# A change to a kernel

A Trainium2 kernel in raw Bass. Each change is traced through the code before it is run; then its result is given, and at the end why.

## The inputs

From the reference program:

~~~python
kernel_name = 'mk_conv_attn_hybrid_d2_conv_nchw512_r4_4f50d7'
~~~

The reference program's inputs, by name, type and shape:

~~~text
x: float32 [2, 128, 16, 16]
L0_conv_log_A: float32 [16]
L0_conv_dt_w: float32 [16]
L0_conv_dt_b: float32 [1]
L0_conv_ln_w: float32 [16, 16]
L0_conv_ln_b: float32 [16, 16]
L1_attn_Wh: float32 [128, 128]
L1_attn_bh: float32 [128]
L1_attn_Wl: float32 [128, 128]
L1_attn_bl: float32 [128]
L1_attn_Wg: float32 [128, 128]
L1_attn_bg: float32 [128]
L1_attn_Wm: float32 [128, 128]
L1_attn_bm: float32 [128]
L1_ffn_W: float32 [8, 128, 128]
~~~

## The kernel

This version passes the check below. Parts that the changes do not touch are left out, as marked.

~~~python
from contextlib import ExitStack
import concourse.bass as bass
from concourse import mybir
ALU = mybir.AluOpType
ACT = mybir.ActivationFunctionType
AX_X = mybir.AxisListType.X
F32 = mybir.dt.float32
def conv_attn_hybrid_kernel(
    nc: bass.Bass,
    x: bass.AP,
    small_params: bass.AP,
    attn_weights: bass.AP,
    W_experts: bass.AP,
    out: bass.AP,
):
    B, C, H, W = x.shape
    P = nc.NUM_PARTITIONS
    N = H * W
    TILES = N // P
    ROWS = P // W
    E = W_experts.shape[1]
    GROUP = C // 32
    BINS = [-1.5, -1.0, -0.5, 0.0, 0.5, 1.0, 1.5]
    EPS = 1e-5
    WARM = [12, 10, 4, 8, 3]
    SOFTPLUS_LINEAR = 40.0
    assert C == P and N % P == 0 and P % W == 0 and E == len(BINS) + 1
    with ExitStack() as ctx:
        def sb(name, shape):
            return ctx.enter_context(nc.sbuf_tensor(name, shape, F32))
        def bank(name):
            return ctx.enter_context(nc.psum_tensor(name, [P, 512], F32))
        def sem(name):
            return ctx.enter_context(nc.semaphore(name))
        turn = sb("turn", [P, P + ROWS])
        identity = turn[:, 0:P]
        row_mask = turn[:, P:P + ROWS]
        group_mean = sb("group_mean", [P, P])
        bins = sb("bins", [P, len(BINS)])
        params = sb("params", [P, 2 * TILES + 5 + H + C])
        ln_col = params[:, 0:2 * TILES]
        bh_col, bl_col, bg_col, dt_w_col, dt_b_col = [params[:, 2 * TILES + i:2 * TILES + i + 1] for i in range(5)]
        log_A_row = params[:, 2 * TILES + 5:2 * TILES + 5 + H]
        bm_row = params[:, 2 * TILES + 5 + H:2 * TILES + 5 + H + C]
        ln_w_col = [ln_col[:, j:j + 1] for j in range(TILES)]
        ln_b_col = [ln_col[:, TILES + j:TILES + j + 1] for j in range(TILES)]
        ln_dt = sb("ln_dt", [P, 2 * TILES])
        A_row = sb("A_row", [P, H])
        attn_w = sb("attn_w", [P, 4, C])
        wh, wl, wg, wm = [attn_w[:, i, :] for i in range(4)]
        experts = sb("experts", [P, E, C])
        x_sb = sb("x_sb", [P, B, N])
        partial = sb("partial", [P, B, 6])
        moments = sb("moments", [P, B, 3])
# ... lines 55 to 60 left out
        row_log = sb("row_log", [P, B])
        row_scale = sb("row_scale", [P, B])
        xhat = sb("xhat", [P, B, N])
        x_proj = sb("x_proj", [P, B, N])
        x_row = sb("x_row", [P, B, H])
        x_centred = sb("x_centred", [P, B, H])
        dt_bias = sb("dt_bias", [P, H])
        dt = sb("dt", [P, B, H])
# ... lines 69 to 75 left out
        scanned = sb("scanned", [P, B, TILES, C])
        tok = sb("tok", [P, B, TILES, C])
# ... lines 78 to 88 left out
        probsT = sb("probsT", [P, B, TILES, TILES, P])
        values = sb("values", [P, B, TILES, C])
# ... lines 91 to 100 left out
        vT = sb("vT", [P, B, N])
        v_picked = sb("v_picked", [P, B, E, N])
        out_sb = sb("out_sb", [P, B, N])
        warm_operand = ctx.enter_context(nc.sbuf_tensor("warm_operand", [P, 512], mybir.dt.bfloat16))
        banks = [bank(f"bank{i}") for i in range(8)]
        group_ps = banks[0][:, 0:2 * B].rearrange("p (b s) -> p b s", s=2)
        ln_dt_ps = banks[6][:, 0:TILES * (P + ROWS)].rearrange("p (j k) -> p j k", j=TILES)
        dt_bias_ps = banks[6][:, TILES * (P + ROWS):TILES * (P + ROWS) + H]
        xhatT_ps = [[banks[(1, 2, 0, 7)[TILES * b + j]][:, 0:C] for j in range(TILES)] for b in range(B)]
        decayT_ps = [banks[3 + b][:, 0:TILES * C].rearrange("p (j c) -> p j c", j=TILES) for b in range(B)]
        xT_ps = banks[5][:, :].rearrange("p (b j c) -> p b j c", b=B, j=TILES)
        def token_tiles(b, n):
            return banks[4 * b + n][:, 0:N].rearrange("p (i c) -> p i c", i=TILES)
        uT_ps = [banks[4 * b][:, 0:N] for b in range(B)]
# ... lines 115 to 119 left out
        values_ps = [token_tiles(b, 3) for b in range(B)]
        probsT_ps = [[token_tiles(b, 2 + i) for i in range(TILES)] for b in range(B)]
# ... lines 122 to 126 left out
        params_loaded = sem("params_loaded")
# ... lines 128 to 131 left out
        identity_ready = sem("identity_ready")
# ... lines 133 to 135 left out
        row_mask_ready = sem("row_mask_ready")
        bins_ready = sem("bins_ready")
        ln_dt_ready = sem("ln_dt_ready")
        warm_operand_ready = sem("warm_operand_ready")
        ln_dt_spread = sem("ln_dt_spread")
        xT_ready = sem("xT_ready")
        group_summed = sem("group_summed")
        xhatT_ready = sem("xhatT_ready")
# ... lines 144 to 150 left out
        values_projected = sem("values_projected")
        probs_turned = sem("probs_turned")
        attended = sem("attended")
        v_turned = sem("v_turned")
        bins_spread = sem("bins_spread")
        experts_done = sem("experts_done")
        x_proj_ready = sem("x_proj_ready")
        x_row_ready = sem("x_row_ready")
        x_centred_ready = sem("x_centred_ready")
        dt_bias_ready = sem("dt_bias_ready")
        dt_ready = sem("dt_ready")
        partial_ready = sem("partial_ready")
        mean_var_ready = sem("mean_var_ready")
        moments_ready = sem("moments_ready")
# ... lines 165 to 170 left out
        xhat_ready = sem("xhat_ready")
# ... lines 172 to 203 left out
        values_ready = sem("values_ready")
        probsT_ready = [sem(f"probsT_ready{i}") for i in range(TILES)]
# ... lines 206 to 213 left out
        def _(sp):
            for b in range(B):
                sp.dma_start(x_sb[:, b, :], x_dram[b]).then_inc(x_loaded[b], 16)
            sp.dma_start(params[:, :], small_params).then_inc(params_loaded, 16)
            sp.dma_start(attn_w[:, :, :], attn_weights).then_inc(attn_w_loaded, 16)
            sp.dma_start(experts[:, :, :], W_experts).then_inc(experts_loaded, 16)
            for b in range(B):
                sp.wait_ge(out_ready, b + 1)
                sp.dma_start(out_dram[b], out_sb[:, b, :]).then_inc(out_stored, 16)
            sp.wait_ge(out_stored, 16 * B)
        @block.gpsimd
        def _(pool):
            nc.gpsimd.memset(identity, 0.0).then_inc(pool_filled, 1)
            nc.gpsimd.memset(group_mean[:, :], 1.0 / GROUP).then_inc(pool_filled, 1)
            nc.gpsimd.memset(row_mask, 1.0).then_inc(pool_filled, 1)
            pool.wait_ge(pool_filled, 3)
            nc.gpsimd.affine_select(out=identity, in_=identity, compare_op=ALU.not_equal, fill=1.0,
                                    base=0, pattern=[[-1, P]], channel_multiplier=1).then_inc(identity_ready, 1)
            grouped = group_mean[:, :].rearrange("p (g k) -> p g k", k=GROUP)
            nc.gpsimd.affine_select(out=grouped, in_=grouped, compare_op=ALU.is_ge, fill=0.0, base=0,
                                    pattern=[[-GROUP, P // GROUP], [0, GROUP]],
                                    channel_multiplier=1).then_inc(group_half_cut, 1)
            pool.wait_ge(group_half_cut, 1)
            nc.gpsimd.affine_select(out=grouped, in_=grouped, compare_op=ALU.is_ge, fill=0.0, base=GROUP - 1,
                                    pattern=[[GROUP, P // GROUP], [0, GROUP]],
                                    channel_multiplier=-1).then_inc(group_mean_ready, 1)
            nc.gpsimd.affine_select(out=row_mask, in_=row_mask, compare_op=ALU.is_ge, fill=0.0, base=0,
                                    pattern=[[-W, ROWS]], channel_multiplier=1).then_inc(mask_half_cut, 1)
            pool.wait_ge(mask_half_cut, 1)
            nc.gpsimd.affine_select(out=row_mask, in_=row_mask, compare_op=ALU.is_ge, fill=0.0,
                                    base=W - 1, pattern=[[W, ROWS]],
                                    channel_multiplier=-1).then_inc(row_mask_ready, 1)
            for i, edge in enumerate(BINS):
                nc.gpsimd.memset(bins[:, i:i + 1], edge).then_inc(bins_ready, 1)
            pool.wait_ge(params_loaded, 16)
            nc.gpsimd.tensor_scalar(ln_dt[:, :], ln_col, dt_w_col, None, ALU.mult).then_inc(ln_dt_ready, 1)
        @block.tensor
        def _(pe):
            def stay_warm(scratch, n, columns=256):
                for _ in range(n):
                    nc.tensor.matmul(scratch[:, 0:columns], warm_operand[:, 0:P], warm_operand[:, 0:columns],
                                     start=True, stop=True)
            def turn_x(b):
                pe.wait_ge(x_loaded[b], 16)
                for j in range(TILES):
                    nc.tensor.transpose(xT_ps[:, b, j, :], x_sb[:, b, j * P:(j + 1) * P],
                                        identity).then_inc(xT_ready, 1)
            def project_tokens(b):
                pe.wait_ge(uT_ready, b + 1)
                if b == 0:
                    pe.wait_ge(attn_w_loaded, 16)
                nc.tensor.matmul(hT_ps[b], wh, uT[:, b, :], start=True, stop=True).then_inc(h_projected, 1)
                nc.tensor.matmul(lT_ps[b], wl, uT[:, b, :], start=True, stop=True).then_inc(l_projected, 1)
                nc.tensor.matmul(gT_ps[b], wg, uT[:, b, :], start=True, stop=True).then_inc(g_projected, 1)
            def turn_tokens(b):
                for i in range(TILES):
                    pe.wait_ge(u_ready, TILES * b + i + 1)
                    last = nc.tensor.transpose(uT_ps[b][:, i * P:(i + 1) * P], u[:, b, i, :], identity)
                last.then_inc(uT_turned, 1)
            def score(b):
                pe.wait_ge(hT_ready, b + 1)
                pe.wait_ge(lT_ready, b + 1)
                for i in range(TILES):
                    nc.tensor.matmul(scores_ps[b][i], lT[:, b, i * P:(i + 1) * P], hT[:, b, :],
                                     start=True, stop=True).then_inc(scores_ready, 1)
            def project_skip(b):
                for i in range(TILES):
                    last = nc.tensor.matmul(skip_ps[b][:, i, :], uT[:, b, i * P:(i + 1) * P], wm,
                                            start=True, stop=True)
                last.then_inc(skip_projected, 1)
            def project_values(b):
                pe.wait_ge(gT_ready, b + 1)
                for i in range(TILES):
                    last = nc.tensor.matmul(values_ps[b][:, i, :], gT[:, b, i * P:(i + 1) * P], wm,
                                            start=True, stop=True)
                last.then_inc(values_projected, 1)
            def turn_probs(b, i):
                pe.wait_ge(probs_ready, TILES * b + i + 1)
                if i == 0:
                    pe.wait_ge(skip_ready, b + 1)
                else:
                    pe.wait_ge(values_ready, b + 1)
                for m in range(TILES):
                    last = nc.tensor.transpose(probsT_ps[b][i][:, m, :], probs[:, b, i, m * P:(m + 1) * P],
                                               identity)
                last.then_inc(probs_turned, 1)
            def attend(b, i):
                pe.wait_ge(values_ready, b + 1)
                pe.wait_ge(probsT_ready[i], b + 1)
                for m in range(TILES):
                    last = nc.tensor.matmul(attended_ps[b][i], probsT[:, b, i, m, :], values[:, b, m, :],
                                            start=(m == 0), stop=(m == TILES - 1))
                last.then_inc(attended, 1)
            def carry_residual(b):
                pe.wait_ge(probsT_ready[0], b + 1)
                for i in range(TILES):
                    pe.wait_ge(tok2_ready, TILES * b + i + 1)
                    nc.tensor.matmul(out_ps[b][:, i * P:(i + 1) * P], tok2[:, b, i, :], identity,
                                     start=(i == 0), stop=False, skip_group_check=True)
            def turn_v(b):
                for i in range(TILES):
                    pe.wait_ge(v_ready, TILES * b + i + 1)
                    last = nc.tensor.transpose(vT_ps[b][:, i * P:(i + 1) * P], v[:, b, i, :], identity)
                last.then_inc(v_turned, 1)
                for i in range(TILES):
                    pe.wait_ge(bin_index_ready, TILES * b + i + 1)
                    last = nc.tensor.transpose(bin_ps[b][:, i * P:(i + 1) * P],
                                               bin_index[:, b, i:i + 1].to_broadcast([P, P]), identity)
                last.then_inc(bins_spread, 1)
            def run_experts(b, first, end):
                if b == 0 and first == 0:
                    pe.wait_ge(experts_loaded, 16)
                for e in range(first, end):
                    pe.wait_ge(picked_ready, E * b + e + 1)
                    last = nc.tensor.matmul(out_ps[b], experts[:, e, :], v_picked[:, b, e, :],
                                            start=False, stop=(e == E - 1), skip_group_check=True)
                if end == E:
                    last.then_inc(experts_done, 1)
            pe.wait_ge(warm_operand_ready, 1)
            stay_warm(banks[4], WARM[0])
            pe.wait_ge(group_mean_ready, 1)
            pe.wait_ge(moments_ready, B)
            nc.tensor.matmul(group_ps, group_mean[:, :], moments[:, :, 0:3:2], start=True,
                             stop=True).then_inc(group_summed, 1)
            pe.wait_ge(row_mask_ready, 1)
            pe.wait_ge(ln_dt_ready, 1)
            for j in range(TILES):
                nc.tensor.matmul(ln_dt_ps[:, j, :], ln_dt[:, j:j + 1].to_broadcast([P, P]), turn[:, :],
                                 start=True, stop=True)
            for j in range(TILES):
                last = nc.tensor.matmul(dt_bias_ps[:, j * ROWS:(j + 1) * ROWS],
                                        ln_dt[:, TILES + j:TILES + j + 1].to_broadcast([P, P]), row_mask,
                                        start=True, stop=True)
            last.then_inc(ln_dt_spread, 1)
            for b in range(B):
                turn_x(b)
            stay_warm(banks[4], WARM[1])
            for b in range(B):
                pe.wait_ge(xhat_ready, b + 1)
                if b == 1:
                    pe.wait_ge(group_copied, 1)
                for j in range(TILES):
                    nc.tensor.transpose(xhatT_ps[b][j], xhat[:, b, j * P:(j + 1) * P],
                                        identity).then_inc(xhatT_ready, 1)
            stay_warm(banks[4], WARM[2])
            for b in range(B):
                pe.wait_ge(decay_ready, b + 1)
                for j in range(TILES):
                    last = nc.tensor.transpose(decayT_ps[b][:, j, :], decay[:, b, j * P:(j + 1) * P], identity)
                last.then_inc(decayT_ready, 1)
            stay_warm(banks[2], WARM[3])
            turn_tokens(0)
            stay_warm(banks[2], WARM[4])
            project_tokens(0)
            score(0)
            project_skip(0)
            project_values(0)
            turn_tokens(1)
            project_tokens(1)
            turn_probs(0, 0)
            turn_probs(0, 1)
            attend(0, 0)
            attend(0, 1)
            score(1)
            project_skip(1)
            project_values(1)
            carry_residual(0)
            turn_probs(1, 0)
            turn_probs(1, 1)
            attend(1, 0)
            attend(1, 1)
            turn_v(0)
            run_experts(0, 0, 4)
            carry_residual(1)
            run_experts(0, 4, 6)
            turn_v(1)
            run_experts(0, 6, E)
            run_experts(1, 0, E)
        @block.vector
        def _(dve):
            nc.vector.memset(warm_operand[:, :], 0.0).then_inc(warm_operand_ready, 1)
            def scan_and_add(b):
                dve.wait_ge(decayT_ready, b + 1)
                for j in range(TILES):
                    dve.wait_ge(xn_ready[j], b + 1)
                    nc.vector.tensor_tensor_scan(scanned[:, b, j, :], decayT_ps[b][:, j, :], xn[:, b, j, :], 0.0,
                                                 ALU.mult, ALU.add).then_inc(scan_ready, 1)
                dve.wait_ge(scan_ready, TILES * (b + 1))
                dve.wait_ge(xT_ready, TILES * (b + 1))
                nc.vector.tensor_tensor(tok[:, b, :, :], scanned[:, b, :, :], xT_ps[:, b, :, :],
                                        ALU.add).then_inc(tok_ready, 1)
                dve.wait_ge(tok_ready, b + 1)
                for i in range(TILES):
                    nc.vector.bn_stats(tok_partial[:, b, i, :], tok[:, b, i, :]).then_inc(tok_partial_ready, 1)
                for i in range(TILES):
                    dve.wait_ge(tok_partial_ready, TILES * b + i + 1)
                    nc.vector.bn_aggr(tok_moments[:, b, i, :], tok_partial[:, b, i, :]).then_inc(tok_moments_ready, 1)
            def normalize_tokens(b):
                dve.wait_ge(tok_scale_ready, b + 1)
                for i in range(TILES):
                    nc.vector.tensor_scalar(u[:, b, i, :], tok[:, b, i, :], tok_moments[:, b, i, 0:1],
                                            tok_scale[:, b, i:i + 1], ALU.subtract, ALU.mult).then_inc(u_ready, 1)
            def score_max(b):
                for i in range(TILES):
                    dve.wait_ge(scores_ready, TILES * b + i + 1)
                    nc.vector.tensor_reduce(neg_max[:, b, i:i + 1], scores_ps[b][i], AX_X, ALU.max,
                                            negate=True).then_inc(neg_max_ready, 1)
            def add_skip_bias(b):
                dve.wait_ge(skip_projected, b + 1)
                nc.vector.tensor_tensor(skip[:, b, :, :], skip_ps[b],
                                        bm_row.unsqueeze(1).to_broadcast([P, TILES, C]),
                                        ALU.add).then_inc(skip_ready, 1)
            def scale_probs(b, i):
                dve.wait_ge(probs_ready, TILES * b + i + 1)
                nc.vector.reciprocal(prob_scale[:, b, i:i + 1], prob_sum[:, b, i:i + 1]).then_inc(prob_scale_ready, 1)
            def mix(b):
                dve.wait_ge(skip_ready, b + 1)
                for i in range(TILES):
                    n = TILES * b + i + 1
                    dve.wait_ge(attended, n)
                    dve.wait_ge(prob_scale_ready, n)
                    nc.vector.scalar_tensor_tensor(mixed[:, b, i, :], attended_ps[b][i], prob_scale[:, b, i:i + 1],
                                                   skip[:, b, i, :], ALU.mult, ALU.add).then_inc(mixed_ready, 1)
                for i in range(TILES):
                    dve.wait_ge(mixed_ready, TILES * b + i + 1)
                    nc.vector.scalar_tensor_tensor(tok2[:, b, i, :], mixed[:, b, i, :], 0.0, tok[:, b, i, :],
                                                   ALU.max, ALU.add).then_inc(tok2_ready, 1)
                for i in range(TILES):
                    dve.wait_ge(tok2_ready, TILES * b + i + 1)
                    nc.vector.bn_stats(tok2_partial[:, b, i, :], tok2[:, b, i, :]).then_inc(tok2_partial_ready, 1)
                for i in range(TILES):
                    dve.wait_ge(tok2_partial_ready, TILES * b + i + 1)
                    nc.vector.bn_aggr(tok2_moments[:, b, i, :],
                                      tok2_partial[:, b, i, :]).then_inc(tok2_moments_ready, 1)
            def normalize_tokens2(b):
                dve.wait_ge(tok2_scale_ready, b + 1)
                for i in range(TILES):
                    nc.vector.tensor_scalar(v[:, b, i, :], tok2[:, b, i, :], tok2_moments[:, b, i, 0:1],
                                            tok2_scale[:, b, i:i + 1], ALU.subtract, ALU.mult).then_inc(v_ready, 1)
                if b == 0:
                    dve.wait_ge(bins_ready, len(BINS))
                for i in range(TILES):
                    dve.wait_ge(v_ready, TILES * b + i + 1)
                    nc.vector.tensor_scalar(bin_hits[:, b, i, :], bins[:, :], v[:, b, i, 0:1], None, ALU.is_lt,
                                            ALU.add, accum_out=bin_index[:, b, i:i + 1]).then_inc(bin_index_ready, 1)
            def pick(b, first, end):
                dve.wait_ge(bins_spread, b + 1)
                dve.wait_ge(vT_ready, b + 1)
                for e in range(first, end):
                    nc.vector.scalar_tensor_tensor(v_picked[:, b, e, :], bin_ps[b], float(e), vT[:, b, :],
                                                   ALU.is_equal, ALU.mult).then_inc(picked_ready, 1)
# ... lines 465 to 467 left out
            for b in range(B):
                dve.wait_ge(partial_ready, b + 1)
                nc.vector.bn_aggr(moments[:, b, 0:2], partial[:, b, :]).then_inc(mean_var_ready, 1)
            for b in range(B):
                dve.wait_ge(mean_var_ready, b + 1)
                nc.vector.scalar_tensor_tensor(moments[:, b, 2:3], moments[:, b, 0:1], moments[:, b, 0:1],
                                               moments[:, b, 1:2], ALU.mult, ALU.add).then_inc(moments_ready, 1)
            nc.vector.tensor_scalar(var_eps[:, :], moments[:, :, 1], EPS * EPS, None, ALU.add).then_inc(var_eps_ready, 1)
            dve.wait_ge(group_summed, 1)
            nc.vector.tensor_copy(group_moments[:, :, :], group_ps).then_inc(group_copied, 1)
            dve.wait_ge(group_copied, 1)
            nc.vector.tensor_tensor(mean_sq[:, :], group_moments[:, :, 0], group_moments[:, :, 0],
                                    ALU.mult).then_inc(mean_sq_ready, 1)
            dve.wait_ge(mean_sq_ready, 1)
            nc.vector.tensor_tensor(group_var[:, :], group_moments[:, :, 1], mean_sq[:, :],
                                    ALU.subtract).then_inc(group_var_ready, 1)
            dve.wait_ge(group_var_ready, 1)
            nc.vector.tensor_scalar(eps_group[:, :], group_var[:, :], 0.0, EPS, ALU.max,
                                    ALU.mult).then_inc(eps_group_ready, 1)
            dve.wait_ge(eps_group_ready, 1)
            dve.wait_ge(var_eps_ready, 1)
            nc.vector.tensor_tensor(row_var[:, :], eps_group[:, :], var_eps[:, :], ALU.add).then_inc(row_var_ready, 1)
            dve.wait_ge(ln_dt_spread, 1)
            for b in range(B):
                nc.vector.tensor_tensor(x_proj[:, b, :].rearrange("p (j n) -> p j n", j=TILES),
                                        x_sb[:, b, :].rearrange("p (j n) -> p j n", j=TILES),
                                        ln_dt_ps[:, :, 0:P], ALU.mult).then_inc(x_proj_ready, 1)
            dve.wait_ge(row_scale_ready, 1)
            for b in range(B):
                nc.vector.tensor_scalar(xhat[:, b, :], x_sb[:, b, :], moments[:, b, 0:1], row_scale[:, b:b + 1],
                                        ALU.subtract, ALU.mult).then_inc(xhat_ready, 1)
            dve.wait_ge(x_proj_ready, B)
            nc.vector.tensor_reduce(x_row[:, :, :], x_proj[:, :, :].rearrange("p b (h w) -> p b h w", w=W), AX_X,
                                    ALU.add).then_inc(x_row_ready, 1)
            nc.vector.tensor_scalar(dt_bias[:, :], dt_bias_ps, dt_b_col, None, ALU.add).then_inc(dt_bias_ready, 1)
            dve.wait_ge(x_row_ready, 1)
            for b in range(B):
                nc.vector.scalar_tensor_tensor(x_centred[:, b, :].rearrange("p (j r) -> p j r", j=TILES),
                                               ln_dt_ps[:, :, P:P + ROWS], moments[:, b, 0:1],
                                               x_row[:, b, :].rearrange("p (j r) -> p j r", j=TILES), ALU.mult,
                                               ALU.subtract, reverse1=True).then_inc(x_centred_ready, 1)
            dve.wait_ge(dt_bias_ready, 1)
            for b in range(B):
                dve.wait_ge(x_centred_ready, b + 1)
                nc.vector.scalar_tensor_tensor(dt[:, b, :], x_centred[:, b, :], row_scale[:, b:b + 1], dt_bias[:, :],
                                               ALU.mult, ALU.add).then_inc(dt_ready, 1)
            dve.wait_ge(dt_ready, B)
            nc.vector.tensor_scalar(dt_clamped[:, :, :], dt[:, :, :], SOFTPLUS_LINEAR, None,
                                    ALU.min).then_inc(dt_clamped_ready, 1)
            dve.wait_ge(dt_log_ready, 1)
            nc.vector.tensor_tensor(dt_soft[:, :, :], dt[:, :, :], dt_log[:, :, :], ALU.max).then_inc(dt_soft_ready, 1)
            dve.wait_ge(dt_soft_ready, 1)
            dve.wait_ge(A_ready, 1)
            nc.vector.tensor_tensor(neg_log_decay[:, :, :], dt_soft[:, :, :],
                                    A_row[:, :].unsqueeze(1).to_broadcast([P, B, H]),
                                    ALU.mult).then_inc(neg_log_decay_ready, 1)
            for b in range(B):
                dve.wait_ge(xhatT_ready, TILES * b + 1)
                nc.vector.tensor_scalar(xn[:, b, 0, :], xhatT_ps[b][0], ln_w_col[0], ln_b_col[0], ALU.mult,
                                        ALU.add).then_inc(xn_ready[0], 1)
            scan_and_add(0)
            normalize_tokens(0)
            scan_and_add(1)
            normalize_tokens(1)
            score_max(0)
            add_skip_bias(0)
            score_max(1)
            for i in range(TILES):
                scale_probs(0, i)
            mix(0)
            add_skip_bias(1)
            for i in range(TILES):
                scale_probs(1, i)
            normalize_tokens2(0)
            pick(0, 0, 4)
            mix(1)
            pick(0, 4, 6)
            normalize_tokens2(1)
            pick(0, 6, E)
            pick(1, 0, E)
        @block.scalar
        def _(act):
            nc.scalar.preload_act_table_set("natural_log_exp_and_others")
            def token_scale(b):
                act.wait_ge(tok_moments_ready, TILES * (b + 1))
                nc.scalar.activation(tok_log[:, b, :], tok_moments[:, b, :, 1], ACT.Ln,
                                     bias=EPS).then_inc(tok_log_ready, 1)
                act.wait_ge(tok_log_ready, b + 1)
                nc.scalar.activation(tok_scale[:, b, :], tok_log[:, b, :], ACT.Exp, scale=-0.5).then_inc(tok_scale_ready, 1)
            def copy_uT(b):
                act.wait_ge(uT_turned, b + 1)
                nc.scalar.copy(uT[:, b, :], uT_ps[b]).then_inc(uT_ready, 1)
            def relu_h(b):
                act.wait_ge(h_projected, b + 1)
                nc.scalar.activation(hT[:, b, :], hT_ps[b], ACT.Relu, bias=bh_col).then_inc(hT_ready, 1)
            def relu_l(b):
                act.wait_ge(l_projected, b + 1)
                nc.scalar.activation(lT[:, b, :], lT_ps[b], ACT.Relu, bias=bl_col).then_inc(lT_ready, 1)
            def relu_g(b):
                act.wait_ge(g_projected, b + 1)
                nc.scalar.activation(gT[:, b, :], gT_ps[b], ACT.Relu, bias=bg_col).then_inc(gT_ready, 1)
            def exponentiate(b, i):
                act.wait_ge(neg_max_ready, TILES * b + i + 1)
                nc.scalar.activation(probs[:, b, i, :], scores_ps[b][i], ACT.Exp, bias=neg_max[:, b, i:i + 1],
                                     accum_out=prob_sum[:, b, i:i + 1]).then_inc(probs_ready, 1)
            def copy_values(b):
                act.wait_ge(values_projected, b + 1)
                nc.scalar.copy(values[:, b, :, :], values_ps[b]).then_inc(values_ready, 1)
            def copy_probsT(b, i):
                act.wait_ge(probs_turned, TILES * b + i + 1)
                nc.scalar.copy(probsT[:, b, i, :, :], probsT_ps[b][i]).then_inc(probsT_ready[i], 1)
            def token_scale2(b):
                act.wait_ge(tok2_moments_ready, TILES * (b + 1))
                nc.scalar.activation(tok2_log[:, b, :], tok2_moments[:, b, :, 1], ACT.Ln,
                                     bias=EPS).then_inc(tok2_log_ready, 1)
                act.wait_ge(tok2_log_ready, b + 1)
                nc.scalar.activation(tok2_scale[:, b, :], tok2_log[:, b, :], ACT.Exp,
                                     scale=-0.5).then_inc(tok2_scale_ready, 1)
            def copy_vT(b):
                act.wait_ge(v_turned, b + 1)
                nc.scalar.copy(vT[:, b, :], vT_ps[b]).then_inc(vT_ready, 1)
            def copy_out(b):
                act.wait_ge(experts_done, b + 1)
                nc.scalar.copy(out_sb[:, b, :], out_ps[b]).then_inc(out_ready, 1)
            act.wait_ge(params_loaded, 16)
            nc.scalar.activation(A_row[:, :], log_A_row, ACT.Exp).then_inc(A_ready, 1)
            act.wait_ge(row_var_ready, 1)
            nc.scalar.activation(row_log[:, :], row_var[:, :], ACT.Ln).then_inc(row_log_ready, 1)
            act.wait_ge(row_log_ready, 1)
            nc.scalar.activation(row_scale[:, :], row_log[:, :], ACT.Exp, scale=-0.5).then_inc(row_scale_ready, 1)
            act.wait_ge(dt_clamped_ready, 1)
            nc.scalar.activation(dt_exp[:, :, :], dt_clamped[:, :, :], ACT.Exp).then_inc(dt_exp_ready, 1)
            act.wait_ge(dt_exp_ready, 1)
            nc.scalar.activation(dt_log[:, :, :], dt_exp[:, :, :], ACT.Ln, bias=1.0).then_inc(dt_log_ready, 1)
            for b in range(B):
                act.wait_ge(xhatT_ready, TILES * b + 2)
                nc.scalar.activation(xn[:, b, 1, :], xhatT_ps[b][1], ACT.Identity, bias=ln_b_col[1],
                                     scale=ln_w_col[1]).then_inc(xn_ready[1], 1)
            act.wait_ge(neg_log_decay_ready, 1)
            for b in range(B):
                nc.scalar.activation(decay[:, b, :].rearrange("p (h w) -> p h w", w=W),
# ... lines 609 to 613 left out
            token_scale(1)
            relu_l(0)
            relu_g(0)
            copy_uT(1)
            exponentiate(0, 0)
            exponentiate(0, 1)
            copy_values(0)
            copy_probsT(0, 0)
            copy_probsT(0, 1)
            relu_h(1)
            relu_l(1)
            relu_g(1)
            exponentiate(1, 0)
            exponentiate(1, 1)
            copy_values(1)
            copy_probsT(1, 0)
            copy_probsT(1, 1)
            token_scale2(0)
            copy_vT(0)
            token_scale2(1)
            copy_vT(1)
            copy_out(0)
            copy_out(1)
_OUTS = [((2, 128, 16, 16), 'float32')]
def kernel(x, L0_conv_log_A, L0_conv_dt_w, L0_conv_dt_b, L0_conv_ln_w, L0_conv_ln_b, L1_attn_Wh, L1_attn_bh,
# ... lines 639 to 643 left out
    P, W = 128, x.shape[3]
    columns = [_np.asarray(a).reshape(-1, P).T for a in (L0_conv_ln_w, L0_conv_ln_b, L1_attn_bh, L1_attn_bl, L1_attn_bg)]
    columns.append(_np.tile(_np.asarray(L0_conv_dt_w), P // W).reshape(P, 1))
    rows = [_np.tile(_np.asarray(a).reshape(1, -1), (P, 1)) for a in (L0_conv_dt_b, L0_conv_log_A, L1_attn_bm)]
# ... lines 648 to 655 left out
    for name, a in laid_out.items():
        a = _np.ascontiguousarray(a)
        arrays[f"in_{name}_dram"] = a
        args.append(nc.dram_tensor(f"in_{name}_dram", a.shape, _mybir.dt.from_np(a.dtype), kind="ExternalInput").ap())
    for i, (shape, dtype) in enumerate(_OUTS):
        dt = _mybir.dt.from_np(_np.dtype(dtype))
        args.append(nc.dram_tensor(f"out_{i}_dram", shape, dt, kind="ExternalOutput").ap())
# ... lines 663 to 667 left out
~~~

## The check

Each version is built for the chip and then run in the instruction-level simulator with its race detector on. The run must end, and the outputs must be finite and agree with the reference within bounds. A version can fail by a data race, a semaphore race, a deadlock, NaN or inf, wrong values, a read of memory that it has not written, or a refusal by the build. The simulator fills memory that was never written with NaN and refuses most reads of bytes that still belong to an earlier tile.

## Change 1, to the kernel above

~~~diff
--- before.py
+++ after.py
@@ -22,7 +22,7 @@
     GROUP = C // 32
     BINS = [-1.5, -1.0, -0.5, 0.0, 0.5, 1.0, 1.5]
     EPS = 1e-5
-    WARM = [12, 10, 4, 8, 3]
+    WARM = [8, 3, 3, 8, 3]
     SOFTPLUS_LINEAR = 40.0
     assert C == P and N % P == 0 and P % W == 0 and E == len(BINS) + 1
     with ExitStack() as ctx:
@@ -32,9 +32,9 @@
             return ctx.enter_context(nc.psum_tensor(name, [P, 512], F32))
         def sem(name):
             return ctx.enter_context(nc.semaphore(name))
-        turn = sb("turn", [P, P + ROWS])
-        identity = turn[:, 0:P]
-        row_mask = turn[:, P:P + ROWS]
+        identity_sb = sb("identity", [P, P])
+        row_mask_sb = sb("row_mask", [P, ROWS])
+        identity, row_mask = identity_sb[:, :], row_mask_sb[:, :]
         group_mean = sb("group_mean", [P, P])
         bins = sb("bins", [P, len(BINS)])
         params = sb("params", [P, 2 * TILES + 5 + H + C])
@@ -45,6 +45,7 @@
         ln_w_col = [ln_col[:, j:j + 1] for j in range(TILES)]
         ln_b_col = [ln_col[:, TILES + j:TILES + j + 1] for j in range(TILES)]
         ln_dt = sb("ln_dt", [P, 2 * TILES])
+        dt_proj = sb("dt_proj", [P, TILES, ROWS])
         A_row = sb("A_row", [P, H])
         attn_w = sb("attn_w", [P, 4, C])
         wh, wl, wg, wm = [attn_w[:, i, :] for i in range(4)]
@@ -61,8 +62,8 @@
         row_log = sb("row_log", [P, B])
         row_scale = sb("row_scale", [P, B])
         xhat = sb("xhat", [P, B, N])
-        x_proj = sb("x_proj", [P, B, N])
-        x_row = sb("x_row", [P, B, H])
+        xT = sb("xT", [P, B, TILES, C])
+        ln_dt_sums = sb("ln_dt_sums", [P, 2, H])
         x_centred = sb("x_centred", [P, B, H])
         dt_bias = sb("dt_bias", [P, H])
         dt = sb("dt", [P, B, H])
@@ -101,14 +102,14 @@
         vT = sb("vT", [P, B, N])
         v_picked = sb("v_picked", [P, B, E, N])
         out_sb = sb("out_sb", [P, B, N])
-        warm_operand = ctx.enter_context(nc.sbuf_tensor("warm_operand", [P, 512], mybir.dt.bfloat16))
+        warm_operand = ctx.enter_context(nc.sbuf_tensor("warm_operand", [P, 256], mybir.dt.bfloat16))
         banks = [bank(f"bank{i}") for i in range(8)]
         group_ps = banks[0][:, 0:2 * B].rearrange("p (b s) -> p b s", s=2)
-        ln_dt_ps = banks[6][:, 0:TILES * (P + ROWS)].rearrange("p (j k) -> p j k", j=TILES)
-        dt_bias_ps = banks[6][:, TILES * (P + ROWS):TILES * (P + ROWS) + H]
+        ln_dt_sums_ps = banks[6][:, 0:2 * H].rearrange("p (s h) -> p s h", s=2)
+        x_row_ps = banks[3][:, 0:B * H].rearrange("p (b h) -> p b h", b=B)
         xhatT_ps = [[banks[(1, 2, 0, 7)[TILES * b + j]][:, 0:C] for j in range(TILES)] for b in range(B)]
         decayT_ps = [banks[3 + b][:, 0:TILES * C].rearrange("p (j c) -> p j c", j=TILES) for b in range(B)]
-        xT_ps = banks[5][:, :].rearrange("p (b j c) -> p b j c", b=B, j=TILES)
+        xT_ps = [banks[(5, 7)[b]][:, 0:N].rearrange("p (j c) -> p j c", j=TILES) for b in range(B)]
         def token_tiles(b, n):
             return banks[4 * b + n][:, 0:N].rearrange("p (i c) -> p i c", i=TILES)
         uT_ps = [banks[4 * b][:, 0:N] for b in range(B)]
@@ -136,8 +137,10 @@
         row_mask_ready = sem("row_mask_ready")
         bins_ready = sem("bins_ready")
         ln_dt_ready = sem("ln_dt_ready")
+        dt_proj_ready = sem("dt_proj_ready")
         warm_operand_ready = sem("warm_operand_ready")
-        ln_dt_spread = sem("ln_dt_spread")
+        ln_dt_summed = sem("ln_dt_summed")
+        x_row_summed = sem("x_row_summed")
         xT_ready = sem("xT_ready")
         group_summed = sem("group_summed")
         xhatT_ready = sem("xhatT_ready")
@@ -154,10 +157,10 @@
         v_turned = sem("v_turned")
         bins_spread = sem("bins_spread")
         experts_done = sem("experts_done")
-        x_proj_ready = sem("x_proj_ready")
-        x_row_ready = sem("x_row_ready")
+        ln_dt_sums_ready = sem("ln_dt_sums_ready")
         x_centred_ready = sem("x_centred_ready")
         dt_bias_ready = sem("dt_bias_ready")
+        xT_copied = sem("xT_copied")
         dt_ready = sem("dt_ready")
         partial_ready = sem("partial_ready")
         mean_var_ready = sem("mean_var_ready")
@@ -243,10 +246,14 @@
             nc.gpsimd.affine_select(out=row_mask, in_=row_mask, compare_op=ALU.is_ge, fill=0.0,
                                     base=W - 1, pattern=[[W, ROWS]],
                                     channel_multiplier=-1).then_inc(row_mask_ready, 1)
+            pool.wait_ge(params_loaded, 16)
+            nc.gpsimd.tensor_scalar(ln_dt[:, :], ln_col, dt_w_col, None, ALU.mult).then_inc(ln_dt_ready, 1)
+            pool.wait_ge(ln_dt_ready, 1)
+            for j in range(TILES):
+                nc.gpsimd.tensor_scalar(dt_proj[:, j, :], row_mask, ln_dt[:, j:j + 1], None,
+                                        ALU.mult).then_inc(dt_proj_ready, 1)
             for i, edge in enumerate(BINS):
                 nc.gpsimd.memset(bins[:, i:i + 1], edge).then_inc(bins_ready, 1)
-            pool.wait_ge(params_loaded, 16)
-            nc.gpsimd.tensor_scalar(ln_dt[:, :], ln_col, dt_w_col, None, ALU.mult).then_inc(ln_dt_ready, 1)
         @block.tensor
         def _(pe):
             def stay_warm(scratch, n, columns=256):
@@ -256,14 +263,16 @@
             def turn_x(b):
                 pe.wait_ge(x_loaded[b], 16)
                 for j in range(TILES):
-                    nc.tensor.transpose(xT_ps[:, b, j, :], x_sb[:, b, j * P:(j + 1) * P],
+                    nc.tensor.transpose(xT_ps[b][:, j, :], x_sb[:, b, j * P:(j + 1) * P],
                                         identity).then_inc(xT_ready, 1)
-            def project_tokens(b):
+            def project_h(b):
                 pe.wait_ge(uT_ready, b + 1)
                 if b == 0:
                     pe.wait_ge(attn_w_loaded, 16)
                 nc.tensor.matmul(hT_ps[b], wh, uT[:, b, :], start=True, stop=True).then_inc(h_projected, 1)
+            def project_l(b):
                 nc.tensor.matmul(lT_ps[b], wl, uT[:, b, :], start=True, stop=True).then_inc(l_projected, 1)
+            def project_g(b):
                 nc.tensor.matmul(gT_ps[b], wg, uT[:, b, :], start=True, stop=True).then_inc(g_projected, 1)
             def turn_tokens(b):
                 for i in range(TILES):
@@ -331,22 +340,28 @@
                     last.then_inc(experts_done, 1)
             pe.wait_ge(warm_operand_ready, 1)
             stay_warm(banks[4], WARM[0])
+            pe.wait_ge(identity_ready, 1)
+            for b in range(B):
+                turn_x(b)
             pe.wait_ge(group_mean_ready, 1)
             pe.wait_ge(moments_ready, B)
             nc.tensor.matmul(group_ps, group_mean[:, :], moments[:, :, 0:3:2], start=True,
                              stop=True).then_inc(group_summed, 1)
             pe.wait_ge(row_mask_ready, 1)
             pe.wait_ge(ln_dt_ready, 1)
-            for j in range(TILES):
-                nc.tensor.matmul(ln_dt_ps[:, j, :], ln_dt[:, j:j + 1].to_broadcast([P, P]), turn[:, :],
-                                 start=True, stop=True)
-            for j in range(TILES):
-                last = nc.tensor.matmul(dt_bias_ps[:, j * ROWS:(j + 1) * ROWS],
-                                        ln_dt[:, TILES + j:TILES + j + 1].to_broadcast([P, P]), row_mask,
-                                        start=True, stop=True)
-            last.then_inc(ln_dt_spread, 1)
-            for b in range(B):
-                turn_x(b)
+            for s in range(2):
+                for j in range(TILES):
+                    last = nc.tensor.matmul(ln_dt_sums_ps[:, s, j * ROWS:(j + 1) * ROWS],
+                                            ln_dt[:, TILES * s + j:TILES * s + j + 1].to_broadcast([P, P]), row_mask,
+                                            start=True, stop=True)
+            last.then_inc(ln_dt_summed, 1)
+            pe.wait_ge(dt_proj_ready, TILES)
+            for b in range(B):
+                pe.wait_ge(xT_copied, b + 1)
+                for j in range(TILES):
+                    last = nc.tensor.matmul(x_row_ps[:, b, j * ROWS:(j + 1) * ROWS], xT[:, b, j, :], dt_proj[:, j, :],
+                                            start=True, stop=True)
+            last.then_inc(x_row_summed, 1)
             stay_warm(banks[4], WARM[1])
             for b in range(B):
                 pe.wait_ge(xhat_ready, b + 1)
@@ -364,25 +379,29 @@
             stay_warm(banks[2], WARM[3])
             turn_tokens(0)
             stay_warm(banks[2], WARM[4])
-            project_tokens(0)
+            project_h(0)
+            project_l(0)
+            project_g(0)
             score(0)
+            turn_tokens(1)
             project_skip(0)
             project_values(0)
-            turn_tokens(1)
-            project_tokens(1)
             turn_probs(0, 0)
             turn_probs(0, 1)
+            project_h(1)
             attend(0, 0)
             attend(0, 1)
+            project_l(1)
+            project_g(1)
             score(1)
             project_skip(1)
             project_values(1)
             carry_residual(0)
             turn_probs(1, 0)
             turn_probs(1, 1)
+            turn_v(0)
             attend(1, 0)
             attend(1, 1)
-            turn_v(0)
             run_experts(0, 0, 4)
             carry_residual(1)
             run_experts(0, 4, 6)
@@ -391,7 +410,7 @@
             run_experts(1, 0, E)
         @block.vector
         def _(dve):
-            nc.vector.memset(warm_operand[:, :], 0.0).then_inc(warm_operand_ready, 1)
+            nc.vector.memset(warm_operand[:, :].bitcast(mybir.dt.uint32), 0).then_inc(warm_operand_ready, 1)
             def scan_and_add(b):
                 dve.wait_ge(decayT_ready, b + 1)
                 for j in range(TILES):
@@ -399,8 +418,8 @@
                     nc.vector.tensor_tensor_scan(scanned[:, b, j, :], decayT_ps[b][:, j, :], xn[:, b, j, :], 0.0,
                                                  ALU.mult, ALU.add).then_inc(scan_ready, 1)
                 dve.wait_ge(scan_ready, TILES * (b + 1))
-                dve.wait_ge(xT_ready, TILES * (b + 1))
-                nc.vector.tensor_tensor(tok[:, b, :, :], scanned[:, b, :, :], xT_ps[:, b, :, :],
+                dve.wait_ge(xT_copied, b + 1)
+                nc.vector.tensor_tensor(tok[:, b, :, :], scanned[:, b, :, :], xT[:, b, :, :],
                                         ALU.add).then_inc(tok_ready, 1)
                 dve.wait_ge(tok_ready, b + 1)
                 for i in range(TILES):
@@ -423,6 +442,12 @@
                 nc.vector.tensor_tensor(skip[:, b, :, :], skip_ps[b],
                                         bm_row.unsqueeze(1).to_broadcast([P, TILES, C]),
                                         ALU.add).then_inc(skip_ready, 1)
+            def copy_values(b):
+                dve.wait_ge(values_projected, b + 1)
+                nc.vector.tensor_copy(values[:, b, :, :], values_ps[b]).then_inc(values_ready, 1)
+            def copy_probsT(b, i):
+                dve.wait_ge(probs_turned, TILES * b + i + 1)
+                nc.vector.tensor_copy(probsT[:, b, i, :, :], probsT_ps[b][i]).then_inc(probsT_ready[i], 1)
             def scale_probs(b, i):
                 dve.wait_ge(probs_ready, TILES * b + i + 1)
                 nc.vector.reciprocal(prob_scale[:, b, i:i + 1], prob_sum[:, b, i:i + 1]).then_inc(prob_scale_ready, 1)
@@ -487,25 +512,17 @@
             dve.wait_ge(eps_group_ready, 1)
             dve.wait_ge(var_eps_ready, 1)
             nc.vector.tensor_tensor(row_var[:, :], eps_group[:, :], var_eps[:, :], ALU.add).then_inc(row_var_ready, 1)
-            dve.wait_ge(ln_dt_spread, 1)
-            for b in range(B):
-                nc.vector.tensor_tensor(x_proj[:, b, :].rearrange("p (j n) -> p j n", j=TILES),
-                                        x_sb[:, b, :].rearrange("p (j n) -> p j n", j=TILES),
-                                        ln_dt_ps[:, :, 0:P], ALU.mult).then_inc(x_proj_ready, 1)
+            dve.wait_ge(ln_dt_summed, 1)
+            nc.vector.tensor_copy(ln_dt_sums[:, :, :], ln_dt_sums_ps).then_inc(ln_dt_sums_ready, 1)
+            dve.wait_ge(ln_dt_sums_ready, 1)
+            nc.vector.tensor_scalar(dt_bias[:, :], ln_dt_sums[:, 1, :], dt_b_col, None,
+                                    ALU.add).then_inc(dt_bias_ready, 1)
+            dve.wait_ge(x_row_summed, 1)
+            for b in range(B):
+                nc.vector.scalar_tensor_tensor(x_centred[:, b, :], ln_dt_sums[:, 0, :], moments[:, b, 0:1],
+                                               x_row_ps[:, b, :], ALU.mult, ALU.subtract,
+                                               reverse1=True).then_inc(x_centred_ready, 1)
             dve.wait_ge(row_scale_ready, 1)
-            for b in range(B):
-                nc.vector.tensor_scalar(xhat[:, b, :], x_sb[:, b, :], moments[:, b, 0:1], row_scale[:, b:b + 1],
-                                        ALU.subtract, ALU.mult).then_inc(xhat_ready, 1)
-            dve.wait_ge(x_proj_ready, B)
-            nc.vector.tensor_reduce(x_row[:, :, :], x_proj[:, :, :].rearrange("p b (h w) -> p b h w", w=W), AX_X,
-                                    ALU.add).then_inc(x_row_ready, 1)
-            nc.vector.tensor_scalar(dt_bias[:, :], dt_bias_ps, dt_b_col, None, ALU.add).then_inc(dt_bias_ready, 1)
-            dve.wait_ge(x_row_ready, 1)
-            for b in range(B):
-                nc.vector.scalar_tensor_tensor(x_centred[:, b, :].rearrange("p (j r) -> p j r", j=TILES),
-                                               ln_dt_ps[:, :, P:P + ROWS], moments[:, b, 0:1],
-                                               x_row[:, b, :].rearrange("p (j r) -> p j r", j=TILES), ALU.mult,
-                                               ALU.subtract, reverse1=True).then_inc(x_centred_ready, 1)
             dve.wait_ge(dt_bias_ready, 1)
             for b in range(B):
                 dve.wait_ge(x_centred_ready, b + 1)
@@ -514,6 +531,9 @@
             dve.wait_ge(dt_ready, B)
             nc.vector.tensor_scalar(dt_clamped[:, :, :], dt[:, :, :], SOFTPLUS_LINEAR, None,
                                     ALU.min).then_inc(dt_clamped_ready, 1)
+            for b in range(B):
+                nc.vector.tensor_scalar(xhat[:, b, :], x_sb[:, b, :], moments[:, b, 0:1], row_scale[:, b:b + 1],
+                                        ALU.subtract, ALU.mult).then_inc(xhat_ready, 1)
             dve.wait_ge(dt_log_ready, 1)
             nc.vector.tensor_tensor(dt_soft[:, :, :], dt[:, :, :], dt_log[:, :, :], ALU.max).then_inc(dt_soft_ready, 1)
             dve.wait_ge(dt_soft_ready, 1)
@@ -531,19 +551,23 @@
             normalize_tokens(1)
             score_max(0)
             add_skip_bias(0)
-            score_max(1)
+            copy_values(0)
+            copy_probsT(0, 0)
             for i in range(TILES):
                 scale_probs(0, i)
+            copy_probsT(0, 1)
             mix(0)
+            score_max(1)
             add_skip_bias(1)
+            normalize_tokens2(0)
+            copy_values(1)
             for i in range(TILES):
                 scale_probs(1, i)
-            normalize_tokens2(0)
-            pick(0, 0, 4)
+            pick(0, 0, 2)
             mix(1)
-            pick(0, 4, 6)
+            pick(0, 2, 5)
             normalize_tokens2(1)
-            pick(0, 6, E)
+            pick(0, 5, E)
             pick(1, 0, E)
         @block.scalar
         def _(act):
@@ -570,9 +594,6 @@
                 act.wait_ge(neg_max_ready, TILES * b + i + 1)
                 nc.scalar.activation(probs[:, b, i, :], scores_ps[b][i], ACT.Exp, bias=neg_max[:, b, i:i + 1],
                                      accum_out=prob_sum[:, b, i:i + 1]).then_inc(probs_ready, 1)
-            def copy_values(b):
-                act.wait_ge(values_projected, b + 1)
-                nc.scalar.copy(values[:, b, :, :], values_ps[b]).then_inc(values_ready, 1)
             def copy_probsT(b, i):
                 act.wait_ge(probs_turned, TILES * b + i + 1)
                 nc.scalar.copy(probsT[:, b, i, :, :], probsT_ps[b][i]).then_inc(probsT_ready[i], 1)
@@ -591,6 +612,9 @@
                 nc.scalar.copy(out_sb[:, b, :], out_ps[b]).then_inc(out_ready, 1)
             act.wait_ge(params_loaded, 16)
             nc.scalar.activation(A_row[:, :], log_A_row, ACT.Exp).then_inc(A_ready, 1)
+            for b in range(B):
+                act.wait_ge(xT_ready, TILES * (b + 1))
+                nc.scalar.copy(xT[:, b, :, :], xT_ps[b]).then_inc(xT_copied, 1)
             act.wait_ge(row_var_ready, 1)
             nc.scalar.activation(row_log[:, :], row_var[:, :], ACT.Ln).then_inc(row_log_ready, 1)
             act.wait_ge(row_log_ready, 1)
@@ -614,22 +638,18 @@
             token_scale(1)
             relu_l(0)
             relu_g(0)
-            copy_uT(1)
             exponentiate(0, 0)
             exponentiate(0, 1)
-            copy_values(0)
-            copy_probsT(0, 0)
-            copy_probsT(0, 1)
+            copy_uT(1)
             relu_h(1)
             relu_l(1)
             relu_g(1)
+            token_scale2(0)
             exponentiate(1, 0)
             exponentiate(1, 1)
-            copy_values(1)
+            copy_vT(0)
             copy_probsT(1, 0)
             copy_probsT(1, 1)
-            token_scale2(0)
-            copy_vT(0)
             token_scale2(1)
             copy_vT(1)
             copy_out(0)
~~~

### Trace

1. The diff in order.
- `WARM` counts change.
- `turn` splits into `identity_sb` and `row_mask_sb`.
- New SBUF: `dt_proj`, `xT`, `ln_dt_sums`. `x_proj` and `x_row` go. `warm_operand` shrinks to 256 columns.
- PSUM: `ln_dt_sums_ps` bank 6, `x_row_ps` bank 3, `xT_ps` banks 5 and 7.
- Semaphores added: `dt_proj_ready`, `ln_dt_summed`, `x_row_summed`, `ln_dt_sums_ready`, `xT_copied`. Three go.
- Pool: `ln_dt` moves before the bins, and two `dt_proj` products follow it.
- PE: `turn_x` moves early, row sums become matmuls, `project_tokens` splits in three, and `turn_tokens(1)`, `project_h(1)` and `turn_v(0)` move.
- DVE: uint32 memset, `tok` from `xT`, new `copy_values` and `copy_probsT`, new head, `xhat` later, tail reordered.
- ACT: copies `xT`, loses `copy_values` and batch 0's `copy_probsT`, tail reordered.

2. Shapes. H=W=16, N=256, TILES=2, ROWS=8, E=8. The memset covers 256 bf16 = 128 uint32 words, all zero. `stay_warm` reads at most columns 0:256, so every byte read is written first, behind `warm_operand_ready`. SBUF growth: `xT` (2 KiB per partition) replaces `x_proj` (2 KiB); the others are tens of bytes. No space question.

3. Pool. `dt_proj[:, j, :]` reads `row_mask` and `ln_dt`; the only wait just before is `pool.wait_ge(ln_dt_ready, 1)`. Is the second `affine_select` on `row_mask` finished? It precedes the `ln_dt` product on the same queue. By the Trainium skill's GPSIMD page, a core starts N+1 only after its own share of N, and completion needs all eight cores including drained writes. `ln_dt_ready` at 1 therefore means all cores have passed the select. The skill's warning concerns reads of another core's partitions without a semaphore; here a wait on a later completion stands, and the read is of the same partitions. The PE of the earlier code reads `identity` behind `row_mask_ready`, a later Pool increment, which uses the same inference. Operands are all SBUF with a [P,1] scalar, legal for Pool.

4. New arithmetic. `x_row_ps[c,b,8j+r] = sum_n xT[n,b,j,c] * row_mask[n,r] * ln_dt[n,j]`, which is the old product summed over row r. For s=0, `ln_dt_sums_ps` sums columns 0 and 1 of `ln_dt` over each row, broadcast over partitions: the old `P:P+ROWS` columns. s=1 uses columns 2 and 3, the old bias. `x_centred` keeps scalar, ops and `reverse1=True`, with `x_row` as second operand. Each instruction has at most one PSUM tensor input. Values agree.

5. Several `start=True` matmuls share banks 6 and 3. Does one destroy another? Each is a single-matmul group on its own eight columns; the flag clears bits, not data, and nothing accumulates. Closed.

6. Head, banks. PE waits `identity_ready`, then `x_loaded[b]`, and writes bank 5, then 7. ACT waits `xT_ready` at 2, then 4, so each bank is complete when read. PE waits `xT_copied` at 1, then 2 before the row matmuls; hence the later `xhatT_ps[1][1]` in bank 7 follows ACT's read. Bank 3: `decayT_ps[0]` follows `decay_ready`, which descends from `dt` and thus from both `x_centred` reads. Bank 6 is copied before `dt_bias`, long before batch 1 projections. Bank 0 keeps `group_copied`.

7. Head, circular waits. ACT copies `xT` before `row_log`; this needs only loads, identity, params and DVE's `warm_operand` memset. PE then does group sums, giving DVE `row_var`. DVE next waits `ln_dt_summed` and `x_row_summed`; PE needs Pool and `xT_copied` for them, nothing from that DVE point. DVE then waits `row_scale_ready`, from ACT. `xhat` comes after `dt_clamped`, before `dt_log_ready`; ACT produces `dt_log` before waiting `xhatT_ready`. No cycle. `xhat` still sits behind the row-scale wait. `tok` waits `xT_copied` at b+1.

8. Middle. PE: `score(0)`, `turn_tokens(1)`, skip, values. `turn_tokens(1)` needs `u_ready` 3 and 4, which DVE issues before `score_max(0)`. Its bank 4 held `decayT_ps[1]`, whose scan reads precede `u`. ACT exponentiates batch 0, then does `copy_uT(1)`; neither needs `project_h(1)`. DVE copies values, raising `values_ready` to 1, then `copy_probsT(0,0)`. `turn_probs(0,1)` needs that value and writes bank 3 after DVE has read values from it, while DVE reads bank 2. `project_h(1)` needs `uT_ready` 2, available after the two exponentials.

9. `probsT_ready[i]` now has two incrementers: DVE for b=0, ACT for b=1. Can ACT meet a wait for 1? ACT's `copy_probsT(1,0)` waits `probs_turned` 3, from `turn_probs(1,0)`, which PE issues after `attend(0,0)`, `attend(0,1)` and `carry_residual(0)` have passed their waits at 1. Value 2 therefore follows value 1 causally for both semaphores. `values_ready` has DVE alone.

10. Second half. DVE: `mix(0)` needs `attended` 2, reached after `project_h(1)`. `score_max(1)` needs `score(1)`, which needs `relu_h(1)` and `relu_l(1)`; ACT runs these before `token_scale2(0)`. `tok2_moments` 2 comes from `mix(0)`, so `token_scale2(0)` proceeds, then exponentials need `neg_max` 3 and 4, already issued ahead of `normalize_tokens2(0)`. DVE `copy_values(1)` feeds `turn_probs(1,1)`.

11. PE `turn_v(0)` needs `v_ready` and `bin_index_ready`, both issued by `normalize_tokens2(0)`. ACT copies `vT(0)` before batch 1 `probsT`; PE attends only after `turn_v(0)`, matching that order. `pick(0,0,2)` needs `vT_ready` 1; `mix(1)` needs `attended` 4. `run_experts(0,0,4)` needs picks 3 and 4, after `mix(1)`, which needs no expert matmul. Picks 5 and 6: the sixth follows `normalize_tokens2(1)`, which needs `token_scale2(1)`, not `turn_v(1)`. `pick(0,5,E)` completes 8, then batch 1. No cycle.

12. Banks of `attended_ps`, `out_ps`, `vT_ps`, `bin_ps`, `scores_ps` and the projections are in omitted lines. Printed dependencies retire batch 0's scores, values, probabilities and attended reads before `v_ready`, so early `turn_v(0)` shows no conflict unless it uses batch 1 banks, which nothing printed suggests.

13. Forecast: no fault established. The riskiest new access is `dt_proj` reading `row_mask`, closed by `pool.wait_ge(ln_dt_ready, 1)`; next is the shared `probsT_ready`, closed by the PE order. The omitted bank assignments leave some doubt. A pass is expected.

Verdict before the run: it passes the check (chance of passing: 85 in 100).

### Result

The version passed the check.

## Why change 1 passed

A near version deadlocked:

~~~text
DeadlockException: Deadlock detected!
simulate(): machine quiescent with 21 timeline(s) still parked — deadlock:
  Core 0: PE waits for ACT, ACT waits for PE.
  Core 0: PE is stuck at I-219 (Matm
~~~

From that version to this one:

~~~diff
--- before.py
+++ after.py
@@ -400,7 +400,7 @@
             turn_probs(1, 0)
             turn_probs(1, 1)
+            turn_v(0)
             attend(1, 0)
             attend(1, 1)
-            turn_v(0)
             run_experts(0, 0, 4)
             carry_residual(1)
~~~

The order that could most easily have broken is on ACT, where `copy_vT(0)` now comes before `copy_probsT(1, 0)` and `copy_probsT(1, 1)`. `copy_vT(0)` waits for `v_turned` at 1, which only `turn_v(0)` on PE raises. `attend(1, 0)` waits for `probsT_ready[0]` at 2, whose second increment comes from `copy_probsT(1, 0)`. PE must therefore issue `turn_v(0)` before `attend(1, 0)`, and this version does.

In the near version `turn_v(0)` stood after `attend(1, 1)`. PE waited in `attend(1, 0)` for an ACT copy queued behind `copy_vT(0)`, and ACT waited there for a transpose queued behind the attend. The message says "PE waits for ACT, ACT waits for PE". Its instruction, `I-219 (Matm`, is cut short; it is likely the first matmul of `attend(1, 0)`.

The kernel before the change also put `turn_v(0)` after the attends, but there ACT ran `copy_probsT(1, 0)` and `copy_probsT(1, 1)` before `copy_vT(0)`, so no cycle existed.

Early `turn_v(0)` closes no new cycle: its `v_ready` and `bin_index_ready` come from `normalize_tokens2(0)`, which needs `token_scale2(0)`, placed on ACT before `copy_vT(0)`. The deciding rule, that each engine's waits block what follows in its program, comes from the code and the message.

The trace in hindsight. Step 11 decided it: it matched ACT's `copy_vT(0)`, placed ahead of batch 1 `probsT`, to PE attending only after `turn_v(0)`. That order excludes the cycle the near version met, although step 13 ranked `dt_proj` as the riskiest access.

Step 2 is false in "the others are tens of bytes": `ln_dt_sums` is 2 × 16 × 4 = 128 bytes per partition; only `dt_proj`, at 64, fits the words. No conclusion changes.

Step 12 rested on left-out bank assignments and the guess "nothing printed suggests". The result settles that the simulator's detector found no conflict there; the chip was not run.

To carry over. When a copy is moved earlier on one engine's queue, check that the instruction raising the semaphore it waits for precedes, on its own engine, every instruction that needs copies now queued behind it. Here `copy_vT(0)` ahead of batch 1's `copy_probsT` required `turn_v(0)` ahead of `attend(1, 0)`.
